# A change to a kernel

A Trainium2 kernel in raw Bass. Each change is traced through the code before it is run; then its result is given, and at the end why.

## The inputs

From the reference program:

~~~python
kernel_name = 'mk_xattn_ffn_d1_seqx_r4_74fbb5'
~~~

The reference program's inputs, by name, type and shape:

~~~text
x: float32 [4, 512, 256]
ctx_1024: float32 [4, 1024, 256]
L0_xattn_ln_l_w: float32 [256]
L0_xattn_ln_l_b: float32 [256]
L0_xattn_ln_c_w: float32 [256]
L0_xattn_ln_c_b: float32 [256]
L0_xattn_Wq: float32 [256, 1024]
L0_xattn_Wkv: float32 [256, 2048]
L0_xattn_Wo: float32 [1024, 256]
L0_xattn_bo: float32 [256]
L0_ffn_Wg: float32 [256, 8]
L0_ffn_alpha: float32 [8]
L0_ffn_ln_w: float32 [8, 256]
L0_ffn_ln_b: float32 [8, 256]
L0_ffn_fc1_w: float32 [8, 256, 1024]
L0_ffn_fc1_b: float32 [8, 1024]
L0_ffn_fc2_w: float32 [8, 1024, 256]
L0_ffn_fc2_b: float32 [8, 256]
~~~

## The kernel

This version passes the check below. Parts that the changes do not touch are left out, as marked.

~~~python
from contextlib import ExitStack
import math
import concourse.bass as bass
from concourse import mybir
F32 = mybir.dt.float32
F16 = mybir.dt.float16
U32 = mybir.dt.uint32
I32 = mybir.dt.int32
AX = mybir.AxisListType
ALU = mybir.AluOpType
ACT = mybir.ActivationFunctionType
P = 128
B = 4
N = 512
S = 1024
D = 256
KD = D // P
H = 16
DH = 64
INNER = H * DH
KI = INNER // P
NT = N // P
ST = S // P
EPS = 1e-5
CLIP = 11.0
W_SCALE = 16.0
LO_SCALE = 2048.0
UNITS = 8
CHUNKS, STEPS = 5, 6
STEPS_BEFORE = [-(-CHUNKS * STEPS * j // UNITS) for j in range(UNITS + 1)]
LEAD = 3
E_RING = 4
P_RING = 4
TT = B * NT
E = 8
F = 1024
KF = F // P
F_SCALE = 64.0
PIECES = 4
TILES = 2 * TT + E - 1
ID_AT, MIX_AT = D, D + 1
ROW_W = D + 1 + E
CLEARED = -(-TILES // B)
def w1_at(e, k, f, part=0):
    return ((e * 2 + part) * KD + k) * F + f * P
def w2_at(e, f):
    return (e * KF + f) * 2 * D
ROW_B1, ROW_LNW, ROW_LNB, ROW_LW, ROW_LB, ROW_CW, ROW_CB = 0, 64, 80, 96, 98, 100, 102
def w_buffers(T):
    space = [T["space"][:, at:at + 4096].rearrange("p (a n) -> p a n", a=PIECES) for at in (8192, 12288)]
    return [T["w_even"], T["w_odd"]] + space + [T["w_even"], T["w_odd"]] * 2
AHEAD = 4
def load_piece(eng, A, dst, e, i):
    if i < KD:
        return eng.dma_start(dst, A["L0_ffn_fc1_w"].rearrange("e (k p) f -> e k p f", p=P)[e, i])
    w2_v = A["L0_ffn_fc2_w"].rearrange("e (h f p) d -> e h p f d", p=P, h=2)
    return eng.dma_start(dst.rearrange("p (f d) -> p f d", d=D), w2_v[e, i - KD])
def attention_block(nc, A, T):
    with ExitStack() as ctx:
        def sb(name, shape, dt):
            return ctx.enter_context(nc.sbuf_tensor(name, shape, dt))
        def sem(name):
            return ctx.enter_context(nc.semaphore(name))
# ... lines 64 to 102 left out
        ps = T["ps"]
        S_BANK, O_BANK, J_BANK = 0, 4, 6
        G_BANK, LOGIT_BANK = 2, 5
        OW = DH + 1
        def o_ps(h, n, width):
            return ps[:, O_BANK + h, n * OW:n * OW + width]
# ... lines 109 to 119 left out
        proj_ready, proj_hi, proj_free = sem("proj_ready"), sem("proj_hi"), sem("proj_free")
        scores_ready, exp_done, clip_done, hi_done, lo_done = (
            sem("scores_ready"), sem("exp_done"), sem("clip_done"), sem("hi_done"), sem("lo_done"))
        pv_done, o_rec_done, attn_done, hi_copied = sem("pv_done"), sem("o_rec_done"), sem("attn_done"), sem("hi_copied")
# ... lines 124 to 130 left out
        FREE = {exp_done: 2, lo_done: E_RING, pv_done: P_RING, proj_free: 1, split_done: 3, x1_done: NT, attn_done: 1}
        block = ctx.enter_context(nc.Block())
        def batch_loop(eng, batch):
            with eng.Fori(0, B - 1) as b:
                batch(b, True)
            batch(B - 1, False)
        def ended_in(j):
            return [c for c in range(CHUNKS) if STEPS_BEFORE[j] < (c + 1) * STEPS <= STEPS_BEFORE[j + 1]]
        def proj_bank(c, parity):
            return J_BANK + (CHUNKS * parity + c) % 2
        def turned_bank(i):
            return 4 + i if i < 4 else i - 4
        def pair_loop(eng, b, pair):
            with eng.Fori(0, KI // 2 - 1) as mm:
                pair(b, 2 * mm, 0, False)
                pair(b, 2 * mm + 1, 1, False)
            pair(b, KI - 2, 0, False)
            pair(b, KI - 1, 1, True)
        @block.sync
        def _(sp):
# ... lines 151 to 159 left out
            def batch(b, more):
# ... lines 161 to 170 left out
                sp.wait_ge(blank_done, 1)
                dst = rows_v[b] if isinstance(b, int) else rows_v[bass.ds(b, 1)].rearrange("o p t d -> (o p) t d")
                sp.dma_start(dst, blank[:].unsqueeze(1).broadcast_to([P, CLEARED, ROW_W])).then_inc(rows_cleared, 16)
                for e in range(1, 1 if more else AHEAD):
                    if e == 1:
                        sp.wait_ge(proj_ready, B * KI * CHUNKS)
                    if e == 2:
                        sp.wait_ge(pv_done, B * KI * UNITS + FREE[pv_done])
                    for i in range(PIECES):
                        load_piece(sp, A, w_buffers(T)[e][:, i], e, i).then_inc(first_loaded, 16)
                sp.wait_ge(x1_done, b * NT + NT + FREE[x1_done])
                dst = acc_v[b] if isinstance(b, int) else acc_v[bass.ds(b, 1)].rearrange("o p t d -> (o p) t d")
                sp.dma_start(dst, x1[:, bass.ds(b * NT, NT), :]).then_inc(acc_set, 16)
            batch_loop(sp, batch)
# ... lines 185 to 188 left out
        def _(pool):
            chain = [0]
            def link(ins):
                chain[0] += 1
                ins.then_inc(pool_chain, 1)
                pool.wait_ge(pool_chain, chain[0])
# ... lines 195 to 204 left out
            PER_ROOT = 3
            def root(b, nth, a, z):
                before = (b * 3 + nth) * PER_ROOT + chain[0]
                pool.wait_ge(moments, b * 3 + nth + 1)
                pool.tensor_tensor(var_eps[:, a:z], mean_var[:, a:z, 1], eps[:, a:z], ALU.add).then_inc(pool_chain, 1)
                pool.tensor_tensor(neg_mean[:, a:z], nought[:, a:z], mean_var[:, a:z, 0], ALU.subtract).then_inc(pool_chain, 1)
                pool.wait_ge(pool_chain, before + 2)
                pool.tensor_tensor(rstd[:, a:z], var_eps[:, a:z], minus_half[:, a:z], ALU.pow).then_inc(pool_chain, 1)
                pool.wait_ge(pool_chain, before + 3)
                pool.tensor_tensor(shift[:, a:z], neg_mean[:, a:z], rstd[:, a:z], ALU.mult).then_inc(rstd_done, 1)
            def roots(b):
                root(b, 0, 8, 12)
                root(b, 1, 0, 8)
                root(b, 2, 12, 16)
            def batch(b, more):
                pool.wait_ge(x_loaded, b * 16 + 16)
                pool.wait_ge(bo_in, 16)
                pool.tensor_tensor(x1[:, bass.ds(b * NT, NT), :], x_in,
                                   bo_all[:].unsqueeze(1).broadcast_to([P, NT, D]), ALU.add).then_inc(residual_done, 1)
                if more:
                    roots(b + 1)
                for nth in range(2):
                    pool.wait_ge(g_moments, b * 2 + nth + 1)
                    pool.tensor_tensor(g_var_eps[:, nth], g_mean_var[:, nth, :, 1], eps[:, 0:NT], ALU.add).then_inc(g_pool_chain, 1)
                    pool.wait_ge(g_pool_chain, b * 2 + nth + 1)
                    pool.tensor_tensor(g_rstd[:, nth], g_var_eps[:, nth], minus_half[:, 0:NT], ALU.pow).then_inc(g_rstd_done, 1)
# ... lines 231 to 233 left out
        def _(act):
# ... lines 235 to 247 left out
            def proj_hi_part(pairs_before, c, parity):
                act.wait_ge(proj_ready, pairs_before * CHUNKS + c + 1)
                if c == 0:
                    act.activation(qrys[:, parity, 0], ps[:, proj_bank(c, parity)], ACT.Copy, scale=1 / W_SCALE).then_inc(proj_hi, 1)
                elif c < 3:
                    bank, t = proj_bank(c, parity), slice((c - 1) * 512, c * 512)
                    act.activation(keys_hi[:, parity, t], ps[:, bank], ACT.Copy, scale=1 / W_SCALE).then_inc(proj_hi, 1)
                else:
                    bank, t = proj_bank(c, parity), slice((c - 3) * 4, (c - 2) * 4)
                    act.activation(vals[:, parity, t, :, 0:DH].rearrange("p t h d -> p (t h) d"),
                                   ps[:, bank, :].rearrange("p (t d) -> p t d", d=DH),
                                   ACT.Copy, scale=1 / W_SCALE).then_inc(proj_hi, 1)
            def exp(unit, j):
                act.wait_ge(scores_ready, unit + 1)
                act.wait_ge(lo_done, unit + 1)
                act.activation(expo[:, j % E_RING],
                               ps[:, S_BANK + 2 * (j % 2):S_BANK + 2 * (j % 2) + 2, :].rearrange("p a b -> p (a b)"),
                               ACT.Exp, scale=DH ** -0.5, bias=math.log(LO_SCALE)).then_inc(exp_done, 1)
            def hi(unit, j):
                act.wait_ge(clip_done, unit + 1)
                act.wait_ge(pv_done, unit + 1)
                act.activation(p_hi[:, j % P_RING], expo[:, j % E_RING], ACT.Copy,
                               scale=1 / LO_SCALE).then_inc(hi_done, 1)
            def attn_hi(b, j):
                act.wait_ge(at_ready, b * KI + j + 1)
                act.activation(attn_t[:, 0, j], ps[:, J_BANK + j % 2], ACT.Copy).then_inc(at_hi, 1)
            def latents(b):
                for nth, src, done in ((0, x_in, lat_first), (2, lat, lat_normed)):
                    act.wait_ge(rstd_done, b * 3 + nth + 1)
                    at = 8 + 2 * nth
                    for t in range(NT):
                        ins = act.activation(lat[:, t, :], src[:, t, :], ACT.Identity, bias=shift[:, at + t:at + t + 1],
                                             scale=rstd[:, at + t:at + t + 1])
                    ins.then_inc(done, 1)
            def gate_copy(b):
                act.wait_ge(g_turned, b + 1)
                for k in range(KD):
                    ins = act.activation(xf_t[:, k], ps[:, G_BANK + k], ACT.Copy)
                ins.then_inc(g_copied, 1)
            def start(b, gate):
                for i in range(6):
                    row_w, row_b, k = (ROW_CW, ROW_CB, i // 2) if i < 4 else (ROW_LW, ROW_LB, i - 4)
                    act.wait_ge(turned, b * 6 + i + 1)
                    if i == 0:
                        act.wait_ge(vec_done, 1)
                    act.wait_ge(split_done, b * 6 + i + 1)
                    hi_part = (ctx_hi[:, k, (i % 2) * N:(i % 2) * N + N] if i < 4 else lat_hi[:, k])
                    for out in (affine[:, i % 3], hi_part)[:2 - i % 2]:
                        ins = act.activation(out, ps[:, turned_bank(i)], ACT.Identity, bias=vec_t[:, row_b + k:row_b + k + 1],
                                             scale=vec_t[:, row_w + k:row_w + k + 1])
                    ins.then_inc(affine_done, 1)
                for c in range(5):
                    proj_hi_part(b * KI, c, 0)
                    if c == 1 and gate:
                        gate_copy(b - 1)
                first = b * (KI * UNITS)
                exp(first, 0)
                exp(first + 1, 1)
                hi(first, 0)
                exp(first + 2, 2)
                hi(first + 1, 1)
            def batch(b, more):
                def pair(b, m, parity, last):
                    unit = (b * KI + m) * UNITS
                    for j in range(UNITS):
                        if not last or j + LEAD < UNITS:
                            exp(unit + j + LEAD, j + LEAD)
                        if not last or j + LEAD - 1 < UNITS:
                            hi(unit + j + LEAD - 1, j + LEAD - 1)
                        if not last:
                            for c in ended_in(j):
                                proj_hi_part(b * KI + m + 1, c, 1 - parity)
                        if last and j < KI - 1:
                            attn_hi(b, j)
                pair_loop(act, b, pair)
                if more:
                    latents(b + 1)
                attn_hi(b, KI - 1)
                if more:
                    start(b + 1, True)
                else:
                    gate_copy(b)
            latents(0)
            act.wait_ge(wkv_loaded, 16)
            for k in range(KD):
                act.activation(wkv_hi[:, k], wkv_in[:, k], ACT.Copy, scale=W_SCALE).then_inc(w_hi_done, 1)
            act.wait_ge(wq_loaded, 16)
            act.activation(wq_hi[:], wq_in, ACT.Copy, scale=W_SCALE).then_inc(w_hi_done, 1)
            act.wait_ge(wo_loaded, 16)
            act.wait_ge(blank_done, 1)
            act.dma_start(T["acc"][TT * P:(TT + 1) * P, :], blank[:, 0:D]).then_inc(acc_cleared, 16)
            act.activation(wo_hi[:], wo_in, ACT.Copy, scale=W_SCALE).then_inc(w_hi_done, 1)
            start(0, False)
            batch_loop(act, batch)
            act.wait_ge(acc_cleared, 16)
        @block.vector
        def _(dve):
            for s in (lo_done, proj_free, split_done, x1_done, attn_done):
                dve.sem_inc(s, FREE[s])
            dve.memset(vec_rows[:], 0.0).then_inc(consts, 1)
            dve.memset(ln_lo_scale[:], math.log(LO_SCALE)).then_inc(consts, 1)
            dve.memset(blank[:], 0.0).then_inc(consts, 1)
            dve.memset(vals[:, :, :, :, DH:DH + 2].rearrange("p a t h d -> p (a t h) d"), 1.0)
            dve.memset(vals_s[:, :, :, :, DH:DH + 2].rearrange("p a t h d -> p (a t h) d"), 1 / LO_SCALE)
            def lo_of(out, full, hi, scale):
                return dve.scalar_tensor_tensor(out=out, in0=full, scalar=scale, in1=hi, op0=ALU.mult, op1=ALU.subtract)
            def proj_lo_part(pairs_before, c, parity):
                dve.wait_ge(proj_hi, pairs_before * CHUNKS + c + 1)
                if c == 0:
                    lo_of(qrys[:, parity, 1], ps[:, proj_bank(c, parity)], qrys[:, parity, 0], 1 / W_SCALE).then_inc(proj_free, 1)
                elif c < 3:
                    bank, t = proj_bank(c, parity), slice((c - 1) * 512, c * 512)
                    lo_of(keys_lo[:, parity, t], ps[:, bank], keys_hi[:, parity, t], 1 / W_SCALE).then_inc(proj_free, 1)
                else:
                    bank, t = proj_bank(c, parity), slice((c - 3) * 4, (c - 2) * 4)
                    v, v_s, v_lo = (a[:, parity, t, :, 0:DH].rearrange("p t h d -> p (t h) d")
                                    for a in (vals, vals_s, vals_lo))
                    dve.tensor_scalar(v_s, v, 1 / LO_SCALE, None, ALU.mult)
                    lo_of(v_lo, ps[:, bank, :].rearrange("p (t d) -> p t d", d=DH), v, 1 / W_SCALE).then_inc(proj_free, 1)
            def clip(unit, j):
                dve.wait_ge(exp_done, unit + 1 + FREE[exp_done])
                e = expo[:, j % E_RING]
                dve.tensor_scalar(e, e, LO_SCALE * math.exp(CLIP), LO_SCALE * math.exp(-CLIP),
                                  ALU.min, ALU.max).then_inc(clip_done, 1)
            def lo(unit, j):
                dve.wait_ge(hi_done, unit + 1)
                dve.scalar_tensor_tensor(out=p_lo[:, j % P_RING], in0=p_hi[:, j % P_RING], scalar=-LO_SCALE,
                                         in1=expo[:, j % E_RING], op0=ALU.mult, op1=ALU.add).then_inc(lo_done, 1)
            def out_norm(pairs_before, m):
                dve.wait_ge(pv_done, pairs_before * UNITS + UNITS + FREE[pv_done])
                dve.reciprocal(o_rec[:], o_all[:, :, :, DH]).then_inc(o_rec_done, 1)
                dve.wait_ge(o_rec_done, pairs_before + 1)
                dve.tensor_tensor(attn[:, :, bass.ds(m * P, P)].rearrange("p n (h d) -> p h n d", h=2), o_all[:, :, :, 0:DH],
                                  o_rec[:].unsqueeze(3).broadcast_to([P, 2, NT, DH]), ALU.mult).then_inc(attn_done, 1)
            CHAIN = 3
            def norms(b):
                steps = [0]
                def link(ins):
                    steps[0] += 1
                    ins.then_inc(dve_chain, 1)
                    dve.wait_ge(dve_chain, b * CHAIN + steps[0])
                def tile_moments(tokens, tiles, at, stats_at):
                    for t in range(tiles):
                        ins = dve.bn_stats(stats[:, stats_at + t, :], tokens[:, t, :])
                    link(ins)
                    dve.sem_inc(wait_taken, 1)
                    for t in range(tiles):
                        ins = dve.bn_aggr(mean_var[:, at + t, :], stats[:, stats_at + t, :])
                    return ins
                dve.wait_ge(x_loaded, b * 16 + 16)
                tile_moments(x_in, NT, 8, ST).then_inc(moments, 1)
                dve.wait_ge(ctx_loaded, b * 16 + 16)
                tile_moments(ctx_in, ST, 0, 0).then_inc(moments, 1)
                dve.wait_ge(moments, b * 3 + 1)
                dve.wait_ge(lat_first, b + 1)
                tile_moments(lat, NT, 12, ST).then_inc(moments, 1)
                dve.wait_ge(rstd_done, b * 3 + 2)
                for t in range(ST):
                    ins = dve.tensor_scalar(ctx_in[:, t, :], ctx_in[:, t, :], mean_var[:, t, 0:1], rstd[:, t:t + 1],
                                            ALU.subtract, ALU.mult)
                ins.then_inc(ctx_normed, 1)
            def attn_lo(b, j):
                dve.wait_ge(at_hi, b * KI + j + 1)
                dve.tensor_tensor(attn_t[:, 1, j], ps[:, J_BANK + j % 2], attn_t[:, 0, j], ALU.subtract).then_inc(at_lo, 1)
            def gate_moments(b, nth):
                g = g_stats[:]
                if nth == 0:
                    dve.wait_ge(x1_done, b * NT + NT + FREE[x1_done])
                    dve.sem_inc(wait_taken, 1)
                else:
                    dve.wait_ge(g_normed, b + 1)
                for t in range(NT):
                    tile = x1[:, bass.ds(b * NT + t, 1), :].rearrange("p o d -> p (o d)") if nth == 0 else xn[:, t, :]
                    ins = dve.bn_stats(g[:, t, :], tile)
                ins.then_inc(g_chain, 1)
                dve.wait_ge(g_chain, b * 2 + nth + 1)
                dve.sem_inc(wait_taken, 1)
                for t in range(NT):
                    ins = dve.bn_aggr(g_mean_var[:, nth, t, :], g[:, t, :])
                ins.then_inc(g_moments, 1)
            def gate_norm(b, nth):
                dve.wait_ge(g_rstd_done, b * 2 + nth + 1)
                for t in range(NT):
                    x1_tile, xf_tile = (a[:, bass.ds(b * NT + t, 1), 0:D].rearrange("p o d -> p (o d)") for a in (x1, xf))
                    src, dst = (x1_tile, xn[:, t, :]) if nth == 0 else (xn[:, t, :], xf_tile)
                    ins = dve.tensor_scalar(dst, src, g_mean_var[:, nth, t, 0:1], g_rstd[:, nth, t:t + 1],
                                            ALU.subtract, ALU.mult)
                if nth == 0:
                    ins.then_inc(g_normed, 1)
            def gate_logits(b):
                dve.wait_ge(logits_ready, b + 1)
                dve.tensor_copy(logits[:, bass.ds(b * NT * E, NT * E)], ps[:, LOGIT_BANK, 0:NT * E]).then_inc(logits_done, 1)
            def start(b, gate):
                for i in range(6):
                    hi_, lo_, k = (ctx_hi, ctx_lo, i // 2) if i < 4 else (lat_hi, lat_lo, i - 4)
                    t = slice((i % 2) * N, (i % 2) * N + N) if i < 4 else slice(0, N)
                    dve.wait_ge(affine_done, b * 6 + i + 1)
                    if i % 2:
                        dve.tensor_copy(hi_[:, k, t], affine[:, i % 3]).then_inc(hi_copied, 1)
                        dve.wait_ge(hi_copied, b * 3 + i // 2 + 1)
                    dve.tensor_tensor(lo_[:, k, t], affine[:, i % 3], hi_[:, k, t], ALU.subtract).then_inc(split_done, 1)
                if gate:
                    gate_moments(b - 1, 0)
                for c in range(5):
                    proj_lo_part(b * KI, c, 0)
                    if gate and c == 0:
                        gate_norm(b - 1, 0)
                    if gate and c == 1:
                        gate_moments(b - 1, 1)
                    if gate and c == 2:
                        gate_norm(b - 1, 1)
                    if gate and c == 3:
                        gate_logits(b - 1)
                first = b * (KI * UNITS)
                clip(first, 0)
                clip(first + 1, 1)
                lo(first, 0)
                clip(first + 2, 2)
                lo(first + 1, 1)
            def batch(b, more):
                def pair(b, m, parity, last):
                    unit = (b * KI + m) * UNITS
                    for j in range(UNITS):
                        if not last or j + LEAD < UNITS:
                            clip(unit + j + LEAD, j + LEAD)
                        if not last or j + LEAD - 1 < UNITS:
                            lo(unit + j + LEAD - 1, j + LEAD - 1)
                        if not last:
                            for c in ended_in(j):
                                proj_lo_part(b * KI + m + 1, c, 1 - parity)
                        if last and j < KI - 1:
                            attn_lo(b, j)
                    out_norm(b * KI + m, m)
                pair_loop(dve, b, pair)
                def output(n):
                    dve.wait_ge(y_ready, b * NT + n + 1)
                    tile = x1[:, bass.ds(b * NT + n, 1), :].rearrange("p o d -> p (o d)")
                    if n == 0:
                        dve.wait_ge(residual_done, b + 1)
                    dve.scalar_tensor_tensor(out=tile, in0=ps[:, n, 0:D], scalar=1 / W_SCALE, in1=tile,
                                             op0=ALU.mult, op1=ALU.add).then_inc(x1_done, 1)
                if more:
                    norms(b + 1)
                attn_lo(b, KI - 1)
                for n in range(NT):
                    output(n)
                if more:
                    start(b + 1, True)
                else:
                    for nth in range(2):
                        gate_moments(b, nth)
                        gate_norm(b, nth)
                    gate_logits(b)
            norms(0)
            for k in range(KD):
                dve.wait_ge(w_hi_done, k + 1)
                lo_of(wkv_lo[:, k], wkv_in[:, k], wkv_hi[:, k], W_SCALE).then_inc(w_lo_done, 1)
                if k == 0:
                    dve.wait_ge(vec_turned, 1)
                    dve.tensor_copy(vec_t[:], ps[:, 7, 0:P]).then_inc(vec_done, 1)
            dve.wait_ge(w_hi_done, KD + 1)
            lo_of(wq_lo[:], wq_in, wq_hi[:], W_SCALE).then_inc(w_lo_done, 1)
            dve.wait_ge(w_hi_done, KD + 2)
            lo_of(wo_lo[:], wo_in, wo_hi[:], W_SCALE).then_inc(w_lo_done, 1)
            start(0, False)
            batch_loop(dve, batch)
        @block.tensor
        def _(pe):
            pe.sem_inc(pv_done, FREE[pv_done])
            pe.wait_ge(ident_done, 1)
            pe.wait_ge(vec_in, 16 * 7)
            pe.transpose(ps[:, 7, 0:P], vec_rows[:], ident[:]).then_inc(vec_turned, 1)
            def pairs3(out, w_hi, w_lo, x_hi, x_lo, first, last):
                pe.matmul(out, w_hi, x_hi, start=first, stop=False, skip_group_check=True)
                pe.matmul(out, w_hi, x_lo, start=False, stop=False, skip_group_check=True)
                return pe.matmul(out, w_lo, x_hi, start=False, stop=last, skip_group_check=True)
            def project_step(m, c, step, parity):
                out = ps[:, proj_bank(c, parity), :]
                if c < 3:
                    k, term = divmod(step, 3)
                    w_hi, w_lo = (wq_hi, wq_lo) if c == 0 else (wkv_hi, wkv_lo)
                    x_hi, x_lo = (lat_hi, lat_lo) if c == 0 else (ctx_hi, ctx_lo)
                    t = slice(0, N) if c == 0 else slice((c - 1) * 512, c * 512)
                    w, x = (w_hi, w_hi, w_lo)[term], (x_hi, x_lo, x_hi)[term]
                    return pe.matmul(out, w[:, k, bass.ds(m * P, P)], x[:, k, t], start=step == 0, stop=step == STEPS - 1,
                                     skip_group_check=True)
                for i in range(step * 4, step * 4 + 4):
                    t4, k, term = i // (3 * KD), i // 3 % KD, i % 3
                    t = slice(((c - 3) * 4 + t4) * P, ((c - 3) * 4 + t4 + 1) * P)
                    x, w = (ctx_hi, ctx_hi, ctx_lo)[term], (wkv_hi, wkv_lo, wkv_hi)[term]
                    ins = pe.matmul(out[:, t4 * P:(t4 + 1) * P], x[:, k, t], w[:, k, bass.ds(m * P + INNER, P)],
                                    start=i == 0, stop=k == KD - 1 and term == 2, skip_group_check=True)
                return ins
            def project(pairs_before, m, steps, parity, first=False):
                for at in steps:
                    c, step = divmod(at, STEPS)
                    if step == 0 and (c > 0 or not first):
                        pe.wait_ge(proj_free, pairs_before * CHUNKS + c)
                    ins = project_step(m, c, step, parity)
                    if step == STEPS - 1:
                        ins.then_inc(proj_ready, 1)
            def scores(unit, st, parity):
                pe.wait_ge(exp_done, unit + 1)
                t = slice(st * P, (st + 1) * P)
                terms = ((keys_hi, 0), (keys_hi, 1), (keys_lo, 0))
                for i, (k, part) in enumerate(terms):
                    for h in range(2):
                        rows = slice(h * DH, (h + 1) * DH)
                        ins = pe.matmul(ps[:, S_BANK + 2 * (st % 2) + h, :], k[rows, parity, t], qrys[rows, parity, part],
                                        start=i == 0, stop=i == len(terms) - 1)
                ins.then_inc(scores_ready, 1)
            def values(unit, pairs_before, st, parity):
                pe.wait_ge(lo_done, unit + 1 + FREE[lo_done])
                if st == 0:
                    pe.wait_ge(attn_done, pairs_before + FREE[attn_done])
                slot = st % P_RING
                for h in range(2):
                    for n in range(NT):
                        w = slice(h * N + n * P, h * N + (n + 1) * P)
                        pe.matmul(o_ps(h, n, OW), p_hi[:, slot, w], vals[:, parity, st, h, 0:OW],
                                  start=st == 0 and n == 0, stop=False, skip_group_check=True)
                        pe.matmul(o_ps(h, n, DH), p_hi[:, slot, w], vals_lo[:, parity, st, h],
                                  start=False, stop=False, skip_group_check=True)
                        ins = pe.matmul(o_ps(h, n, OW), p_lo[:, slot, w], vals_s[:, parity, st, h, 0:OW],
                                        start=False, stop=st == ST - 1, skip_group_check=True)
                ins.then_inc(pv_done, 1)
            def need(pairs_before, chunks):
                pe.wait_ge(proj_free, pairs_before * CHUNKS + chunks + FREE[proj_free])
            def turn(b, i):
                if i == 0:
                    pe.wait_ge(ctx_normed, b + 1)
                if i == 4:
                    pe.wait_ge(x1_done, b * NT + NT)
                    pe.wait_ge(lat_normed, b + 1)
                src, k, t0 = (ctx_in, i // 2, (i % 2) * 4) if i < 4 else (lat, i - 4, 0)
                for t in range(4):
                    ins = pe.transpose(ps[:, turned_bank(i), t * P:(t + 1) * P],
                                       src[:, t0 + t, k * P:(k + 1) * P], ident[:])
                ins.then_inc(turned, 1)
            def turn_attn(b, j):
                pe.wait_ge(attn_done, b * KI + j + 1 + FREE[attn_done])
                if j >= 2:
                    pe.wait_ge(at_lo, b * KI + j - 1)
                for n in range(NT):
                    ins = pe.transpose(ps[:, J_BANK + j % 2, n * P:(n + 1) * P], attn[:, n, j * P:(j + 1) * P], ident[:])
                ins.then_inc(at_ready, 1)
            def project_out(n, j):
                t = slice(n * P, (n + 1) * P)
                return pairs3(ps[:, n, 0:D], attn_t[:, 0, j, t], attn_t[:, 1, j, t], wo_hi[:, j], wo_lo[:, j],
                              j == 0, j == KI - 1)
            def gate_turn(b):
                pe.wait_ge(g_normed, b + 1)
                for k in range(KD):
                    for t in range(NT):
                        ins = pe.transpose(ps[:, G_BANK + k, t * P:(t + 1) * P], xn[:, t, k * P:(k + 1) * P], ident[:])
                ins.then_inc(g_turned, 1)
            def gate_logits(b):
                pe.wait_ge(wg_in, 16)
                pe.wait_ge(g_copied, b + 1)
                for t in range(NT):
                    for k in range(KD):
                        ins = pe.matmul(ps[:, LOGIT_BANK, t * E:(t + 1) * E], xf_t[:, k, t * P:(t + 1) * P], wg[:, k],
                                        start=t == 0 and k == 0, stop=k == KD - 1, skip_group_check=True)
                ins.then_inc(logits_ready, 1)
            def start(b, gate):
                turn(b, 4)
                turn(b, 5)
                pe.wait_ge(split_done, b * 6 + 6 + FREE[split_done])
                pe.wait_ge(w_lo_done, KD + 1)
                for c in range(CHUNKS):
                    project(b * KI, 0, range(c * STEPS, (c + 1) * STEPS), 0, not gate)
                    if gate and c == 1:
                        gate_turn(b - 1)
                    if gate and c == 2:
                        gate_logits(b - 1)
                need(b * KI, 3)
                first = b * (KI * UNITS)
                for j in range(LEAD):
                    scores(first + j, j, 0)
                if gate:
                    pe.wait_ge(logits_done, b)
            def batch(b, more):
                def pair(b, m, parity, last):
                    before = b * KI + m
                    unit = before * UNITS
                    for j in range(UNITS):
                        if j + LEAD < UNITS:
                            if j + LEAD == 4:
                                need(before, 3)
                            scores(unit + j + LEAD, j + LEAD, parity)
                        elif not last:
                            if j + LEAD == UNITS:
                                need(before + 1, 2)
                            scores(unit + j + LEAD, j + LEAD - UNITS, 1 - parity)
                        if not last:
                            project(before + 1, m + 1, range(STEPS_BEFORE[j], STEPS_BEFORE[j + 1]), 1 - parity)
                        if j == 0:
                            need(before, 4)
                        if j == 4:
                            need(before, 5)
                        if last and j < KI - 1:
                            turn_attn(b, j)
                        values(unit + j, before, j, parity)
                pair_loop(pe, b, pair)
                pe.wait_ge(at_lo, b * KI + KI - 1)
                pe.wait_ge(w_lo_done, KD + 2)
                for n in range(NT):
                    for j in range(KI - 1):
                        project_out(n, j)
                turn_attn(b, KI - 1)
                if more:
                    for i in range(2):
                        turn(b + 1, i)
                pe.wait_ge(at_lo, b * KI + KI)
                for n in range(NT):
                    project_out(n, KI - 1).then_inc(y_ready, 1)
                if more:
                    for i in range(2, 4):
                        turn(b + 1, i)
                if more:
                    start(b + 1, True)
                else:
                    gate_turn(b)
                    gate_logits(b)
            for i in range(4):
                if i == 3:
                    pe.wait_ge(vec_done, 1)
                turn(0, i)
            start(0, False)
            batch_loop(pe, batch)
def experts_block(nc, A, T, out):
    rows, acc = T["rows"], T["acc"]
    with ExitStack() as ctx:
        def sb(name, shape, dt):
            return ctx.enter_context(nc.sbuf_tensor(name, shape, dt))
        def sem(name):
            return ctx.enter_context(nc.semaphore(name))
        ident, vec_t, ps = T["ident"], T["vec_t"], T["ps"]
        w_in = w_buffers(T)
        w1 = T["space"][:].bitcast(F16)
        def w1_piece(e, k, part):
            return w1[:, w1_at(e, k, 0, part):w1_at(e, k, 0, part) + F]
        w2 = sb("w2", [P, E * KF * 2 * D], F16)
        def w2_piece(e, i):
            at = w2_at(e, (i - KD) * 4)
            both = w2[:, at:at + 4 * 2 * D].rearrange("p (f c d) -> p f c d", c=2, d=D)
            return both[:, :, 0], both[:, :, 1]
        lnw_all = sb("lnw_all", [P, E * KD], F32)
        b1_all = sb("b1_all", [P, E * KF], F32)
        b2_all = sb("b2_all", [P, E * D], F32)
        xf = T["xf"]
        logits = T["logits"][:].rearrange("p (t e) -> p t e", e=E)
        gate_sums = w2[:, w2_at(E - 1, 0):].bitcast(F32)
        work = w_in[1][:].rearrange("p a c -> p (a c)")
        alpha = sb("alpha", [P, E], F32)
        expert_no, tile_no = sb("expert_no", [P, E], F32), sb("tile_no", [P, TILES], F32)
        before, ones = sb("before", [P, P], F32), sb("ones", [P, P], F32)
        before_h, ones_h, both = sb("before_h", [P, P], F16), sb("ones_h", [P, P], F16), sb("both", [P, TT, E], F16)
        up_to = sb("up_to", [P, E, E], F32)
        gap, gap_exp = sb("gap", [P, TT], F32), sb("gap_exp", [P, TT], F32)
        share = sb("share", [P, 2, TT], F32)
        count_i, tiles_i = sb("count_i", [P, E], I32), sb("tiles_i", [P, E], I32)
        tiles_f = sb("tiles_f", [P, E], F32)
        run_end, run_start = sb("run_end", [P, E], F32), sb("run_start", [P, E], F32)
        place_f, place_u = sb("place_f", [P, 2, TT], F32), sb("place_u", [P, 2, TT], U32)
        owner_f, owner = sb("owner_f", [P, TILES], F32), sb("owner", [P, TILES], I32)
        weights_at = sb("weights_at", [P, TILES], I32)
        x_in, y_out = xf[:, 0:2], xf[:, 2:4, 0:D]
        x_in_bits = xf[:].bitcast(U32)[:, 0:2]
        xt_hi = xf[:, 4, 0:D].bitcast(F16).rearrange("p (s k n) -> p s k n", s=2, k=KD)
        xt_lo = xf[:, 5, 0:D].bitcast(F16).rearrange("p (s k n) -> p s k n", s=2, k=KD)
        mix_next, token_next, token_now = sb("mix_next", [P, 2], F32), sb("token_next", [P, 2], U32), sb("token_now", [P, 2], U32)
        b1_now = sb("b1_now", [P, 2, KF], F32)
        hid = work[:, 0:1024].rearrange("p (h c) -> p h c", h=2)
        hid_hi = work[:, 1024:2048].bitcast(F16).rearrange("p (s h c) -> p s h c", s=2, h=2)
        hid_lo = work[:, 2048:3072].bitcast(F16).rearrange("p (s h c) -> p s h c", s=2, h=2)
        def gate_sum(i, shape):
            a, b = shape
            return gate_sums[:, i * TT * E:i * TT * E + a * b].rearrange("p (a b) -> p a b", b=b)
        top, top_no = (gate_sum(i, (TT, E)) for i in range(2))
        top_at = gate_sum(3, (TT, E)).bitcast(U32)
        chosen = gate_sums[:, 4 * TT * E:6 * TT * E].rearrange("p (c t e) -> p c t e", c=2, e=E)
        scratch, place, part = (gate_sum(i, (TT, E)) for i in range(6, 9))
        passed, scratch_e = gate_sum(9, (TILES, E)), gate_sum(12, (E, E))
        RANK_BANK, COUNT_BANK, BIAS_BANK = 5, 6, 7
        H_BANKS = ((0, 1), (6, 7))
        Y_BANK, X_BANK = 2, 4
        gate_in, gate_const, pool_chain, dve_chain = sem("gate_in"), sem("gate_const"), sem("e_pool_chain"), sem("e_dve_chain")
        w_loaded = [[sem(f"w_loaded{odd}{i}") for i in range(PIECES)] for odd in range(2)]
        def wait_loaded(eng, e, i):
            if e >= AHEAD:
                eng.wait_ge(w_loaded[e % 2][i], (e - AHEAD) // 2 * 16 + 16)
        w_hi_done, w_lo_done, bias_ready, bias_done = sem("e_w_hi"), sem("e_w_lo"), sem("bias_ready"), sem("bias_done")
        lnw_done = sem("lnw_done")
        gap_done, gap_exp_done, chosen_done, ranks_ready = sem("gap_done"), sem("gap_exp_done"), sem("chosen_done"), sem("ranks_ready")
        halves_done, places_done, owners_done, sorted_rows = sem("halves_done"), sem("places_done"), sem("owners_done"), sem("sorted_rows")
        row_loaded = [sem(f"row_loaded{i}") for i in range(2)]
        x_turned, x_hi_done, x_lo_done, b1_picked = sem("x_turned"), sem("x_hi_done"), sem("x_lo_done"), sem("b1_picked")
        h_ready, gelu_done, hid_hi_done, hid_done, hid_used = (
            sem("h_ready"), sem("gelu_done"), sem("hid_hi_done"), sem("hid_done"), sem("hid_used"))
        y_hi_done, y_sum_done, y_done, y_added = sem("y_hi_done"), sem("y_sum_done"), sem("y_done"), sem("y_added")
        meta_picked, row_added, stored, wait_taken = sem("meta_picked"), sem("row_added"), sem("stored"), sem("e_wait_taken")
        FREE = {gelu_done: 4, hid_done: 2, hid_used: 4, x_lo_done: 2, y_done: 2, b1_picked: 1, y_added: 2}
        block = ctx.enter_context(nc.Block())
        def tile_loop(eng, pair):
            with eng.Fori(0, (TILES - 2) // 2) as i:
                pair(i, 3)
            for i in range((TILES - 2) // 2, (TILES + 1) // 2):
                pair(i, TILES - 1 - 2 * i)
        assert TILES % 2 == 1
        @block.sync
        def _(sp):
            for e in range(AHEAD, E):
                for i in range(PIECES):
                    last = e - AHEAD if e - AHEAD < 2 else e - 2
                    sp.wait_ge(w_lo_done, last * PIECES + i + 1)
                    if i < KD:
                        sp.wait_ge(bias_ready, last * KD + i + 1)
                    load_piece(sp, A, w_in[e][:, i], e, i).then_inc(w_loaded[e % 2][i], 16)
            sp.wait_ge(sorted_rows, 2 * TT * 16)
            rows_v = rows.rearrange("(t p) d -> t p d", p=P)
            for t in range(2):
                sp.dma_start(x_in[:, t], rows_v[t]).then_inc(row_loaded[t], 16)
            for t in range(2, 4):
                sp.wait_ge(x_turned, t - 1)
                sp.wait_ge(meta_picked, t - 1)
                sp.dma_start(x_in[:, t % 2], rows_v[t]).then_inc(row_loaded[t % 2], 16)
            def load(t, parity):
                sp.wait_ge(x_turned, t - 1)
                sp.wait_ge(meta_picked, t - 1)
                src = rows_v[t] if isinstance(t, int) else rows_v[bass.ds(t, 1)].rearrange("o p d -> (o p) d")
                sp.dma_start(x_in[:, parity], src).then_inc(row_loaded[parity], 16)
            with sp.Fori(0, (TILES - 4) // 2) as i:
                for parity in range(2):
                    load(2 * i + 4 + parity, parity)
            load(TILES - 1, 0)
            sp.wait_ge(y_added, TILES + FREE[y_added])
            sp.dma_start(out.rearrange("b n d -> (b n) d").rearrange("(p r) d -> p (r d)", p=P),
                         acc[0:TT * P, :].rearrange("(p r) d -> p (r d)", p=P)).then_inc(stored, 16)
            sp.wait_ge(stored, 16)
        @block.gpsimd
        def _(pool):
            pool.iota(expert_no[:], [[1, E]], base=0, channel_multiplier=0, allow_small_or_imprecise_dtypes=True).then_inc(gate_const, 1)
            pool.iota(tile_no[:], [[1, TILES]], base=0, channel_multiplier=0, allow_small_or_imprecise_dtypes=True).then_inc(gate_const, 1)
            pool.memset(ones[:], 1.0).then_inc(gate_const, 1)
            pool.memset(up_to[:], 1.0).then_inc(pool_chain, 1)
            pool.wait_ge(pool_chain, 1)
            pool.wait_ge(gate_const, 3)
            pool.affine_select(out=before[:], in_=ones[:], compare_op=ALU.is_gt, fill=0.0, base=0,
                               pattern=[[1, P]], channel_multiplier=-1).then_inc(gate_const, 1)
            pool.affine_select(out=up_to[:], in_=up_to[:], compare_op=ALU.is_ge, fill=0.0, base=0,
                               pattern=[[1, E], [-1, E]], channel_multiplier=0).then_inc(gate_const, 1)
            pool.iota(xf[:].bitcast(I32)[:, :, ID_AT], [[P, TT]], base=0, channel_multiplier=1).then_inc(gate_const, 1)
            pool.wait_ge(gate_const, 6)
            pool.wait_ge(places_done, 1)
            for t in range(TT):
                for c in range(2):
                    pool.indirect_dma_start(rows, bass.IndirectOffsetOnAxis(ap=place_u[:, c, t:t + 1], axis=0),
                                            xf[:, t, :], None).then_inc(sorted_rows, 16)
            pool.sem_inc(y_added, FREE[y_added])
            def pair(i, more):
                for parity in range(min(more + 1, 2)):
                    t = 2 * i + parity
                    pool.wait_ge(y_done, t + 1 + FREE[y_done])
                    pool.sem_inc(wait_taken, 1)
                    pool.indirect_dma_start(acc, bass.IndirectOffsetOnAxis(ap=token_now[:, parity:parity + 1], axis=0),
                                            y_out[:, parity], None, compute_op=ALU.add).then_inc(row_added, 16)
                    pool.wait_ge(row_added, t * 16 + 16)
                    pool.sem_inc(y_added, 1)
            tile_loop(pool, pair)
        @block.scalar
        def _(act):
            act.sem_inc(gelu_done, FREE[gelu_done])
            act.dma_start(alpha[:], A["L0_ffn_alpha"].partition_broadcast(P)).then_inc(gate_in, 16)
            act.dma_start(b2_all[:], A["L0_ffn_fc2_b"].rearrange("e d -> (e d)").partition_broadcast(P)).then_inc(gate_in, 16)
            def weights_hi(pieces):
                for piece in pieces:
                    e, i = divmod(piece, PIECES)
                    wait_loaded(act, e, i)
                    if e >= AHEAD and i == 0:
                        below = 2 + (e - AHEAD) // 2
                        act.wait_ge(w_lo_done, (below + 1) * PIECES)
                        act.wait_ge(bias_ready, (below + 1) * KD)
                    if i < KD:
                        if piece == 0:
                            act.wait_ge(lnw_done, 1)
                        ins = act.activation(w1_piece(e, i, 0), w_in[e][:, i], ACT.Identity,
                                             scale=lnw_all[:, e * KD + i:e * KD + i + 1])
                    else:
                        ins = act.activation(w2_piece(e, i)[0], w_in[e][:, i].rearrange("p (f d) -> p f d", d=D),
                                             ACT.Copy, scale=F_SCALE)
# ... lines 839 to 843 left out
            def x_hi(t, parity):
                act.wait_ge(x_turned, t + 1)
                act.activation(xt_hi[:, parity].rearrange("p k n -> p (k n)"), ps[:, X_BANK + parity, 0:KD * P],
                               ACT.Copy).then_inc(x_hi_done, 1)
            def gelu(t, parity, half):
                act.wait_ge(h_ready, 2 * t + half + 1)
                act.wait_ge(hid_done, 2 * t + half + 1)
                if half == 0:
                    act.wait_ge(b1_picked, t + 1 + FREE[b1_picked])
                for f in range(4):
                    c = slice(f * P, (f + 1) * P)
                    ins = act.activation(hid[:, half, c], ps[:, H_BANKS[parity][half], c], ACT.Gelu_apprx_tanh,
                                         bias=b1_now[:, parity, half * 4 + f:half * 4 + f + 1], scale=1 / F_SCALE)
                ins.then_inc(gelu_done, 1)
# ... lines 858 to 862 left out
            def pair(i, more):
                for parity in range(min(more, 2)):
                    t = 2 * i + parity
                    gelu(t + 1, 1 - parity, 0)
                    if more >= 2 + parity:
                        x_hi(t + 2, parity)
                    gelu(t + 1, 1 - parity, 1)
            tile_loop(act, pair)
        @block.vector
        def _(dve):
# ... lines 873 to 875 left out
            def link(ins):
                chain[0] += 1
                ins.then_inc(dve_chain, 1)
                dve.wait_ge(dve_chain, chain[0])
            def weights_lo(pieces):
                for piece in pieces:
                    e, i = divmod(piece, PIECES)
                    dve.wait_ge(w_hi_done, piece + 1)
                    if i < KD:
                        full, w_hi, w_lo, scale = w_in[e][:, i], w1_piece(e, i, 0), w1_piece(e, i, 1), lnw_all[:, e * KD + i:e * KD + i + 1]
                    else:
                        full, scale = w_in[e][:, i].rearrange("p (f d) -> p f d", d=D), F_SCALE
                        w_hi, w_lo = w2_piece(e, i)
                    dve.scalar_tensor_tensor(out=w_lo, in0=full, scalar=scale, in1=w_hi,
                                             op0=ALU.mult, op1=ALU.subtract).then_inc(w_lo_done, 1)
# ... lines 891 to 947 left out
            def owner_of(t):
                return dve.value_load(owner[0:1, bass.ds(t, 1)], min_val=0, max_val=E - 1)
            def pick_b1(t, parity):
                dve.tensor_copy(b1_now[:, parity], b1_all[:, bass.ds(owner_of(t) * KF, KF)]).then_inc(b1_picked, 1)
            def x_lo(t, parity):
                dve.wait_ge(x_hi_done, t + 1)
                dve.tensor_tensor(xt_lo[:, parity].rearrange("p k n -> p (k n)"), ps[:, X_BANK + parity, 0:KD * P],
                                  xt_hi[:, parity].rearrange("p k n -> p (k n)"), ALU.subtract).then_inc(x_lo_done, 1)
            def split(t, parity, half):
                dve.wait_ge(gelu_done, 2 * t + half + 1 + FREE[gelu_done])
                dve.wait_ge(hid_used, 2 * t + half + 1)
                dve.tensor_copy(hid_hi[:, parity, half], hid[:, half]).then_inc(hid_hi_done, 1)
                dve.wait_ge(hid_hi_done, 2 * t + half + 1)
                dve.tensor_tensor(hid_lo[:, parity, half], hid[:, half], hid_hi[:, parity, half],
                                  ALU.subtract).then_inc(hid_done, 1)
# ... lines 963 to 976 left out
            def pick_meta(t, parity):
                e = owner_of(t)
                dve.wait_ge(y_done, t + 1)
                dve.tensor_copy(token_next[:, parity:parity + 1], x_in_bits[:, parity, ID_AT:ID_AT + 1])
                dve.tensor_copy(mix_next[:, parity:parity + 1], x_in[:, parity, bass.ds(e + MIX_AT, 1)]).then_inc(meta_picked, 1)
# ... lines 982 to 1004 left out
            def bias_sums(e):
                for k in range(KD):
                    wait_loaded(pe, e, k)
                    for f in range(KF):
                        c = e * KF + f
                        ins = pe.matmul(ps[:, BIAS_BANK, c:c + 1], w_in[e][:, k, f * P:(f + 1) * P],
                                        vec_t[:, ROW_LNB + e * KD + k:ROW_LNB + e * KD + k + 1],
                                        start=e == 0 and k == 0 and f == 0, stop=k == KD - 1, skip_group_check=True)
                    ins.then_inc(bias_ready, 1)
# ... lines 1014 to 1030 left out
            def weights_of(t):
                return pe.value_load(weights_at[0:1, bass.ds(t, 1)], min_val=0, max_val=(E - 1) * 2 * KD * F)
            def turn(i, t, parity):
                pe.wait_ge(row_loaded[parity], (i + 1) * 16)
                pe.wait_ge(x_lo_done, t + 1)
                for k in range(KD):
                    ins = pe.transpose(ps[:, X_BANK + parity, k * P:(k + 1) * P], x_in[:, parity, k * P:(k + 1) * P], ident[:])
                ins.then_inc(x_turned, 1)
            def fc1_ready(t, half):
                if half == 0:
                    pe.wait_ge(x_lo_done, t + 1 + FREE[x_lo_done])
            def fc1_part(e, parity, half, f):
                out = ps[:, H_BANKS[parity][half], f * P:(f + 1) * P]
                for k in range(KD):
                    w_hi, w_lo = (w1[:, bass.ds(e + w1_at(0, k, half * 4 + f, part), P)] for part in range(2))
                    pe.matmul(out, w_hi, xt_hi[:, parity, k], start=f == 0 and k == 0, stop=False, skip_group_check=True)
                    pe.matmul(out, w_hi, xt_lo[:, parity, k], start=False, stop=False, skip_group_check=True)
                    ins = pe.matmul(out, w_lo, xt_hi[:, parity, k], start=False, stop=k == KD - 1, skip_group_check=True)
                return ins
            def fc1(t, e, parity, half):
                fc1_ready(t, half)
                for f in range(4):
                    ins = fc1_part(e, parity, half, f)
                ins.then_inc(h_ready, 1)
            def fc2_ready(t, half):
                pe.wait_ge(hid_done, 2 * t + half + 1 + FREE[hid_done])
            def fc2_part(e, parity, half, f):
                c, w = slice(f * P, (f + 1) * P), w2[:, bass.ds(e + w2_at(0, half * 4 + f), 2 * D)]
                pe.matmul(ps[:, Y_BANK + parity], hid_hi[:, parity, half, c], w,
                          start=half == 0 and f == 0, stop=False, skip_group_check=True)
                return pe.matmul(ps[:, Y_BANK + parity, 0:D], hid_lo[:, parity, half, c], w[:, 0:D],
                                 start=False, stop=half == 1 and f == 3, skip_group_check=True)
            def fc2(t, e, parity, half):
                fc2_ready(t, half)
                for f in range(4):
                    ins = fc2_part(e, parity, half, f)
                ins.then_inc(hid_used, 1)
# ... lines 1068 to 1098 left out
def program(nc, A, out):
    with ExitStack() as ctx:
        T = {
            "space": ctx.enter_context(nc.sbuf_tensor("space", [P, 16384], F32)),
            "xf": ctx.enter_context(nc.sbuf_tensor("xf", [P, TT, ROW_W], F32)),
            "w_even": ctx.enter_context(nc.sbuf_tensor("w_even", [P, PIECES, 1024], F32)),
            "w_odd": ctx.enter_context(nc.sbuf_tensor("w_odd", [P, PIECES, 1024], F32)),
            "logits": ctx.enter_context(nc.sbuf_tensor("logits", [P, TT * E], F32)),
            "x1": ctx.enter_context(nc.sbuf_tensor("x1", [P, TT, D], F32)),
            "ident": ctx.enter_context(nc.sbuf_tensor("ident", [P, P], F32)),
            "vec_t": ctx.enter_context(nc.sbuf_tensor("vec_t", [P, P], F32)),
            "ps": ctx.enter_context(nc.psum_tensor("ps", [P, 8, 512], F32)),
        }
        T["rows"] = nc.dram_tensor("rows_by_expert", (B * CLEARED * P, ROW_W), F32, kind="Internal").ap()
        T["acc"] = nc.dram_tensor("acc", ((TT + 1) * P, D), F32, kind="Internal").ap()
        attention_block(nc, A, T)
        experts_block(nc, A, T, out)
INPUTS = ["x", "ctx_1024", "L0_xattn_ln_l_w", "L0_xattn_ln_l_b", "L0_xattn_ln_c_w", "L0_xattn_ln_c_b",
          "L0_xattn_Wq", "L0_xattn_Wkv", "L0_xattn_Wo", "L0_xattn_bo", "L0_ffn_Wg", "L0_ffn_alpha",
          "L0_ffn_ln_w", "L0_ffn_ln_b", "L0_ffn_fc1_w", "L0_ffn_fc1_b", "L0_ffn_fc2_w", "L0_ffn_fc2_b"]
def kernel(**inputs):
# ... lines 1120 to 1124 left out
    for name in INPUTS:
        a = np.ascontiguousarray(inputs[name])
        arrays[f"in_{name}"] = a
        aps[name] = nc.dram_tensor(f"in_{name}", a.shape, mybir.dt.from_np(a.dtype), kind="ExternalInput").ap()
    out = nc.dram_tensor("out", (B, N, D), F32, kind="ExternalOutput").ap()
# ... lines 1130 to 1133 left out
~~~

## The check

Each version is built for the chip and then run in the instruction-level simulator with its race detector on. The run must end, and the outputs must be finite and agree with the reference within bounds. A version can fail by a data race, a semaphore race, a deadlock, NaN or inf, wrong values, a read of memory that it has not written, or a refusal by the build. The simulator fills memory that was never written with NaN and refuses most reads of bytes that still belong to an earlier tile.

## Change 1, to the kernel above

~~~diff
--- before.py
+++ after.py
@@ -470,6 +470,8 @@
                     for j in range(UNITS):
                         if not last or j + LEAD < UNITS:
                             clip(unit + j + LEAD, j + LEAD)
+                        if j == UNITS - 1:
+                            out_norm(b * KI + m, m)
                         if not last or j + LEAD - 1 < UNITS:
                             lo(unit + j + LEAD - 1, j + LEAD - 1)
                         if not last:
@@ -477,7 +479,6 @@
                                 proj_lo_part(b * KI + m + 1, c, 1 - parity)
                         if last and j < KI - 1:
                             attn_lo(b, j)
-                    out_norm(b * KI + m, m)
                 pair_loop(dve, b, pair)
                 def output(n):
                     dve.wait_ge(y_ready, b * NT + n + 1)
@@ -643,7 +644,7 @@
                             project(before + 1, m + 1, range(STEPS_BEFORE[j], STEPS_BEFORE[j + 1]), 1 - parity)
                         if j == 0:
                             need(before, 4)
-                        if j == 4:
+                        if j == (1 if last else 4):
                             need(before, 5)
                         if last and j < KI - 1:
                             turn_attn(b, j)
~~~

### Trace

1. Hunks in order.
 - Hunk 1 (DVE, `pair`) adds `out_norm(b * KI + m, m)` at `j == UNITS - 1`, between clip and lo. It touches PSUM banks 4 and 5 (`o_all`), `o_rec`, `attn`, `pv_done`, `o_rec_done` and `attn_done`.
 - Hunk 2 deletes the call after the j loop, so `lo(unit + 9)` and `proj_lo_part(…, 4, …)` now follow out_norm.
 - Hunk 3 (PE, `pair`) moves `need(before, 5)` from j=4 to j=1 in the last pair only. It touches `proj_free`.

2. Constants: UNITS=8, KI=8, STEPS_BEFORE = 0,4,8,12,15,19,23,27,30. Chunks c=0..4 end in j=1,2,4,6,7. Each out_norm still runs once per pair, so `attn_done` and `o_rec_done` keep their totals.

3. Can DVE stall in the moved out_norm? Take pair q with unit u=8q. It waits `pv_done` >= u+8+4, meaning values(u+7) is complete. PE at j=7 first runs scores(u+10), which waits `exp_done` >= u+11. With 2 free counts that is exp(u+8), issued by ACT at j=5. That exp needs scores(u+8) from PE j=5 and `lo_done` >= u+9, which with 4 free is lo(u+4) from DVE j=2.
 Next, project steps 27..29 contain no step 0. Step 24, at j=6, waits `proj_free` >= 5(q+1)+4. With one free count that is c=2, which DVE finished at j=4. Then values(u+7) needs lo(u+7), issued by DVE at j=5. Nothing needed sits behind out_norm.

4. The clip before it, clip(u+10), needs exp(u+10). That needs scores(u+10) and `lo_done` >= u+11, meaning lo(u+6) from DVE j=4. ACT ahead of it runs hi(u+8), needing clip(u+8) and values(u+4), and proj_hi c=3. All are available, so there is no cycle at q=0, 3 or 6.

5. After out_norm, lo(u+9) waits for hi(u+9): clip(u+9) is from DVE j=6, and `pv_done` >= u+10 is values(u+5). PE's values(u+8) at the next j=0 needs lo(u+8), already issued at j=6, and `attn_done`, now earlier. Expo slot 1 and p_lo slot 1 keep their `hi_done` and `pv_done` guards.

6. Does PE overwrite banks 4 and 5 during out_norm? values at st=0 has `pe.wait_ge(attn_done, pairs_before + FREE[attn_done])`, which counts out_norm of the previous pair. The reciprocal-to-multiply dependency keeps its `o_rec_done` wait.

7. What did the old order give away silently? `attn_done` used to follow proj_lo c=4 of the next pair, so passing values st=0 implied that bank was drained. Now it does not. Who relied on it?
 In the last pair (m=7, parity 1), proj_bank(3,1) = 6+8%2 = 6 and proj_bank(4,1) = 6+9%2 = 7. turn_attn(b,0) writes bank 6 and turn_attn(b,1) writes bank 7. Its own wait, `attn_done` >= b*8+3, concerns pair 1 and says nothing of chunk 4. With `need` left at j=4 the transpose could hit bank 7 while ACT or DVE still reads it. In the new code `need(before, 5)` at j=1 stands above `turn_attn(b, j)`. It waits `proj_free` >= 5·before+6, exactly 1 plus all chunks through c=4. DVE's proj_lo follows ACT's proj_hi by `proj_hi`, so both readers are finished.

8. Bank 6 at j=0 of the last pair: `need(before, 4)` comes first and covers chunk 3. That one closes at once.

9. Does the earlier need block? proj_lo c=4 of pair 7 sits in DVE pair 6 j=7. It needs values(pair 6, st 7), hi(u+9) and proj_hi c=4 from ACT j=7, all fed by PE work before pair 7 j=1. No stall.

10. Non-last pairs: project c=0 of the next pair waits `proj_free` >= 5(q+1), chunk 3 of the current pair, whose bank it reuses. c=1 waits one more, chunk 4. vals_lo and vals_s tiles 4..7 are read from j=4, after `need(before, 5)`, kept there; tiles 0..3 fall under need 4.

11. WAR on double buffers: proj_lo c=4 writes the parity last read by pair q-1. It waits `proj_hi`, behind `proj_ready` of matmuls issued after those values. The Trainium skill's TensorE page says matmuls complete in program order, so this is closed.

12. Last pair on DVE: at j=7 clip, lo, proj_lo and attn_lo are all skipped (KI-1=7), so out_norm's place is effectively unchanged. `project_out` and `norms(b+1)` see the same order. In the sync block, `proj_ready` 160 follows PE matmuls alone. `pv_done` 260 lies after the last pair's need. The overlays of `space` are in omitted lines, but no ordering before those waits got weaker.

13. Operands and engines are unchanged. The riskiest access is turn_attn(b,1) into bank 7, closed by `if j == (1 if last else 4):` with `need(before, 5)`. No fault was found; the forecast is a pass.

Verdict before the run: it passes the check (chance of passing: 93 in 100).

### Result

The version passed the check. It also gave the right result on a Trainium2 chip.

## Why change 1 passed

A near version failed with a data race:

~~~text
PsumBankConflict: PSUM bank conflict (core 0): PE WRITE(ps) and the earlier DVE READ(ps) both use PSUM bank 7, partitions 0-31, and nothing orders them: the earlier instruction is DVE instruction #246 and engine PE is only synchronized with DVE instructions through #243.
[cut]
~~~

From that version to this one:

~~~diff
--- before.py
+++ after.py
@@ -645,5 +645,5 @@
                         if j == 0:
                             need(before, 4)
-                        if j == 4:
+                        if j == (1 if last else 4):
                             need(before, 5)
                         if last and j < KI - 1:
~~~

The easiest place to break is PSUM bank 7 in the last pair. There `proj_bank(4, 1)` is 6 + 9 % 2 = 7, and `turn_attn(b, 1)` transposes into `J_BANK + 1` = 7. Before the change, `out_norm` of pair 6 followed `proj_lo_part` of chunk 4. PE's wait `pe.wait_ge(attn_done, pairs_before + FREE[attn_done])` in `values` at st 0 therefore also covered that DVE read. Now `attn_done` is raised before the read, and the wait inside `turn_attn(b, 1)` asks only for b*8 + 3.

`if j == (1 if last else 4):` places `need(before, 5)` ahead of `turn_attn(b, 1)`. It waits for `proj_free` >= 5*before + 6, which is one free count plus every chunk through chunk 4.

The near version differs only in `if j == 4:`. Its message names PE WRITE against DVE READ in bank 7, with PE synchronized through #243 and the read at #246. Likely #243 is the multiply of `out_norm`, followed by `lo`, the `vals_s` scaling and the `lo_of` of chunk 4.

The deciding rule comes from the message and from the Trainium skill's PSUM page: accesses by two engines to one bank and quadrant must be ordered. The counts come from the code.

The trace in hindsight. The forecast was right. Step 7 decided it: it found that `attn_done` no longer implies that chunk 4 is drained, and predicted the bank 7 conflict with `need` left at j=4, which the near version's message confirms. Recounted: STEPS_BEFORE 0,4,8,12,15,19,23,27,30; chunks end in j=1,2,4,6,7; `proj_ready` 160; `pv_done` 260. The result settles the deadlock questions of steps 3, 4, 5 and 9 for this build. Step 12 left the `space` overlays open because their lines are left out; the passing check and the right result on the chip expose no fault there.

To carry over. When an increment is moved ahead of other work on its engine, list the later accesses that its waiters used to cover by that engine's order. Check that each one, here a PSUM bank read, is still covered by some wait before the other engine reuses the bank.
